# A change to a kernel

A Trainium2 kernel in Tile for eight cores. Each change is traced through the code before it is run; then its result is given, and at the end why.

## The inputs

From the reference program:

~~~python
kernel_name = 'mk_metaformer_d1_conv_nchw2048_r4_c02cf1'
_drawn_inputs = setup_float32
def setup_float32(seed: int=0):
    np.random.seed(seed)
    _w = jnp.asarray
    def _rec_inputs():
        import jax
        import jax.numpy as jnp
        _gk = jax.random.key(0)
        x = -0.0002221 + 1 * jax.random.normal(jax.random.fold_in(_gk, 1), (16, 512, 24, 8), jnp.float32)
        return x
    x = _rec_inputs()
    def _L0_conv_setup():
        import jax, jax.numpy as jnp
        from jax import lax
        import numpy as np
        B, C, H, W = (16, 512, 24, 8)
        CR = C // 8
        key = jax.random.key(0)
        k1, k2, k3, k4 = jax.random.split(key, 4)
        x = jax.random.normal(k1, (B, C, H, W), dtype=jnp.float32)
        fc1_w = jax.random.normal(k2, (CR, C), dtype=jnp.float32) * (1.0 / np.sqrt(C))
        fc2_w = jax.random.normal(k3, (C, CR), dtype=jnp.float32) * (1.0 / np.sqrt(CR))
        sa_w = jax.random.normal(k4, (1, 2, 7, 7), dtype=jnp.float32) * 0.1
        return {'x': x, 'fc1_w': fc1_w, 'fc2_w': fc2_w, 'sa_w': sa_w}
    _L0_conv_all = _L0_conv_setup()
    _L0_conv_in = {k: v for k, v in _L0_conv_all.items() if k in ('fc1_w', 'fc2_w', 'sa_w')}
    del _L0_conv_all
    def _L0_ffn_setup():
        import jax, jax.numpy as jnp
        import numpy as np
        EPS = 1e-05
        def _bitlinear(x, w):
            rms = jax.lax.rsqrt(jnp.maximum(jnp.mean(w * w), EPS))
            w_quant = jnp.clip(jnp.round(w * rms), -1.0, 1.0) / rms
            w_quant = jax.lax.stop_gradient(w_quant - w) + w
            scale = 127.0 / jnp.maximum(jnp.max(jnp.abs(x), axis=-1, keepdims=True), EPS)
            x_quant = jnp.clip(jnp.round(x * scale), -128.0, 127.0) / scale
            x_quant = jax.lax.stop_gradient(x_quant - x) + x
            return jnp.einsum('bsd,fd->bsf', x_quant, w_quant)
        key = jax.random.key(0)
        k1, k2, k3 = jax.random.split(key, 3)
        n_embd, d_ff = (512, 2048)
        B, S = (4, 512)
        x = jax.random.normal(k1, (B, S, n_embd), dtype=jnp.float32)
        w1 = jax.random.normal(k2, (d_ff, n_embd), dtype=jnp.float32) * 0.02
        w2 = jax.random.normal(k3, (n_embd, d_ff), dtype=jnp.float32) * 0.02
        return {'x': x, 'w1': w1, 'w2': w2}
    _L0_ffn_all = _L0_ffn_setup()
    _L0_ffn_in = {k: v for k, v in _L0_ffn_all.items() if k in ('w1', 'w2')}
    del _L0_ffn_all
    return {'x': x, 'L0_conv_fc1_w': _L0_conv_in['fc1_w'], 'L0_conv_fc2_w': _L0_conv_in['fc2_w'], 'L0_conv_sa_w': _L0_conv_in['sa_w'], 'L0_ffn_w1': _L0_ffn_in['w1'], 'L0_ffn_w2': _L0_ffn_in['w2']}
def setup_float32(seed=0):
    import zlib
    import numpy as np
    out = dict(_drawn_inputs(seed))
    spreads = {}
    factors = {}
    for name, (base, spread) in spreads.items():
        noise = np.random.default_rng([zlib.crc32(name.encode()), seed]).standard_normal(out[name].shape)
        drawn = base * np.exp(spread * noise) if base else spread * noise
        out[name] = jnp.asarray(drawn.astype(out[name].dtype))
    for name, factor in factors.items():
        out[name] = (out[name] * factor).astype(out[name].dtype)
    return out
def setup_inputs():
    return {k: jnp.asarray(v).astype(jnp.bfloat16) for k, v in setup_float32(0).items()}
~~~

## The kernel

This version passes the check below.

~~~python
import concourse.bass as bass
from concourse import mybir
from concourse.libnrt import (
    PhysicalAddress,
    get_dma_mask_from_physical,
    logical_to_physical_core_id,
)
from concourse.masks import make_identity
F32 = mybir.dt.float32
BF = mybir.dt.bfloat16
FP16 = mybir.dt.float16
ALU = mybir.AluOpType
ACT = mybir.ActivationFunctionType
AX = mybir.AxisListType
MAGIC = 1536.0
MESH = ("core_a", "core_b", "hbm")
PIECES = {0: [(0, 0, 128), (1, 0, 64)], 1: [(1, 64, 128), (2, 0, 128)]}
def input_shard_spec():
    return {
        "x": (MESH, None, None, None),
        "L0_ffn_w1": (MESH, None),
        "L0_ffn_w2": (None, MESH),
    }
def kernel(tc, ins, outs):
    nc = tc.nc
    x, fc1, fc2, saw = ins["x"], ins["L0_conv_fc1_w"], ins["L0_conv_fc2_w"], ins["L0_conv_sa_w"]
    w1, w2 = ins["L0_ffn_w1"], ins["L0_ffn_w2"]
    out = outs[0]
    V, S, T, G, SY = nc.vector, nc.scalar, nc.tensor, nc.gpsimd, nc.sync
    ET = mybir.EngineType
    with (
        tc.sbuf_pool(name="const", bufs=1) as cp,
        tc.tile_pool(name="dram", bufs=1, space=bass.MemoryType.DRAM) as dp,
        tc.psum_pool(name="ps", bufs=1) as pp,
    ):
        def psA(shape, dt, name):
            return pp.tile(shape, dt, tag="A", bufs=4, name=name)
        def psT(shape, dt, name):
            return pp.tile(shape, dt, tag="T", bufs=2, name=name)
        def psM(shape, dt, name):
            return pp.tile(shape, dt, tag="M", bufs=2, name=name)
        def sb(shape, dt, name):
            return cp.tile(shape, dt, name=name, tag=name, bufs=1)
        sumall = [sb([1, 8, 2], F32, f"sumall{k}") for k in range(2)]
        w1all = [sb([128, 8, 4, 128], BF, f"w1all{i}") for i in range(2)]
        w2all = sb([128, 8, 2, 512], BF, "w2all")
        gath = [[sb([128, 4, 384], BF, f"gath{k}{d}") for d in range(2)] for k in range(4)]
        xs = sb([128, 2, 4, 192], BF, "xs")
        xv = x.rearrange("b (p j) h w -> p b j (h w)", j=4)
        w1r = sb([128, 2, 512], BF, "w1r")
        w2r = sb([128, 4, 256], BF, "w2r")
        fc1r = sb([64, 512], BF, "fc1r")
        fc2r = sb([128, 4, 64], BF, "fc2r")
        pad = sb([94, 15], BF, "pad")
        V.memset(pad[:], 0.0)
        SY.dma_start(out=xs[:, 0], in_=xv[:, 0])
        S.dma_start(out=xs[:, 1], in_=xv[:, 1])
        SY.dma_start(out=w1r[:], in_=w1.rearrange("(i p) c -> p i c", i=2))
        for ch in range(2):
            SY.dma_start(out=pad[ch * 47 + 20:ch * 47 + 27, 4:11], in_=saw[0, ch])
        SY.dma_start(out=fc1r[:], in_=fc1[:, :])
        SY.dma_start(out=fc2r[:], in_=fc2.rearrange("(p j) r -> p j r", j=4))
        cc_cm = tc.collective(
            replica_groups=[list(range(8))],
            shared_outs=[*[t[:] for t in sumall], *[t[:] for t in w1all], w2all[:], *[g[:] for p in gath for g in p]], sems=13)
        cc = cc_cm.__enter__()
        ms_cm = tc.manual_schedule(engines={ET.PE, ET.DVE, ET.Activation, ET.Pool})
        ms_cm.__enter__()
        warm = sb([128, 1], F32, "warm")
        V.memset(warm[:], 0.0)
        S.activation(warm[:], warm[:], ACT.Gelu)
        idb = sb([128, 128], BF, "idb")
        make_identity(nc, idb[:])
        ones = sb([128, 128], F32, "ones")
        V.memset(ones[:], 1.0)
        nhalf = sb([128, 1], F32, "nhalf")
        V.memset(nhalf[:], -0.5)
        eps2 = sb([128, 1], F32, "eps2")
        V.memset(eps2[:], 1e-5)
        phalf = sb([128, 1], F32, "phalf")
        V.memset(phalf[:], 0.5)
        idh = sb([128, 128], FP16, "idh")
        make_identity(nc, idh[:])
        idf = sb([128, 128], F32, "idf")
        G.tensor_copy(idf[:], idb[:])
        rev = sb([96, 96], BF, "rev")
        G.memset(rev[:], 0.0)
        G.affine_select(out=rev[:], in_=rev[:], compare_op=ALU.not_equal, fill=1.0,
                        base=-95, pattern=[[1, 96]], channel_multiplier=1)
        sel = sb([128, 3, 2], BF, "sel")
        V.memset(sel[:], 0.0)
        V.memset(sel[:, 0, 0:1], 1.0)
        V.memset(sel[0:64, 1, 0:1], 1.0)
        V.memset(sel[64:128, 1, 1:2], 1.0)
        V.memset(sel[:, 2, 1:2], 1.0)
        NP = 47 * 15
        pd = dp.tile([94, 15], BF, name="pd")
        SY.dma_start(out=pd[:], in_=pad[:])
        SY.dma_start(out=w2r[:], in_=w2.rearrange("(p j) f -> p j f", j=4))
        traw = []
        for hf in range(2):
            t = sb([96, 2, 360], BF, f"thalf{hf}")
            for ch in range(2):
                src = pd[0:1, 0:1]
                src = bass.AP(tensor=src.tensor, offset=src.offset + ch * NP + hf * 12 * 15,
                              ap=[[15, 12], [1, 8], [1, 353]])
                SY.dma_start(out=t[:, ch, 0:353], in_=src)
            traw.append(t)
        nxt = [sb([128, 512], BF, f"nxt{c}") for c in range(3)]
        xn = [sb([128, 512], BF, f"xn{c}") for c in range(3)]
        px, stt, mv, rs1 = {}, {}, {}, {}
        pT = [pp.tile([128, 2, 384], BF, tag="A", bufs=4, name=f"xnT{h}") for h in range(2)]
        def x_transposes(c, psl, v):
            if c not in px:
                px[c] = (psA if c == 2 else psT)([128, 512], BF, "xp")
            for j in range(4):
                T.transpose(px[c][psl, j * 128:(j + 1) * 128], v[:, j, :], idb[:])
        def ln1_bn(c):
            st = stt[c] = sb([128, 6], F32, f"st{c}")
            V.bn_stats(st[:], px[c][:])
        def ln1_aggr(c):
            m = mv[c] = sb([128, 2], F32, f"mv{c}")
            V.bn_aggr(m[:], stt[c][:])
            S.activation(nxt[c][:], px[c][:], ACT.Identity, scale=-1.0, bias=m[:, 0:1])
        def ln1_rs(c):
            m = mv[c]
            ve = sb([128, 1], F32, f"ve{c}")
            V.tensor_scalar(out=ve[:], in0=m[:, 1:2], scalar1=1e-6, scalar2=None, op0=ALU.add)
            rs1[c] = sb([128, 1], F32, f"rs{c}")
            G.tensor_tensor(out=rs1[c][:], in0=ve[:], in1=nhalf[:], op=ALU.pow)
        def ln1_apply(c):
            V.tensor_scalar(out=xn[c][:], in0=nxt[c][:], scalar1=rs1[c][:], scalar2=-1.0, op0=ALU.mult, op1=ALU.mult)
        def ln1_transposes(c):
            for j in range(4):
                T.transpose(pT[j // 2][:, j % 2, c * 128:(c + 1) * 128], xn[c][:, j * 128:(j + 1) * 128], idb[:])
        ssum = sb([128, 4], F32, "ssum")
        mysum = sb([1, 2, 2], F32, "mysum")
        def sumsq(k, i, w):
            junk = sb([128, 512], BF, f"sqw{k}{i}")
            S.activation(junk[:], w, ACT.Square, accum_out=ssum[:, 2 * k + i:2 * k + i + 1])
        def send_sum(k):
            pm = psM([1, 2], F32, "pm_sum")
            T.matmul(pm[:], lhsT=ones[:, 0:1], rhs=ssum[:, 2 * k:2 * k + 2], start=True, stop=True)
            return pm
        def send_sum2(k, pm):
            S.copy(mysum[:, k, :], pm[:])
            inc = cc.remote_dma_broadcast_einops(sumall[k][:], mysum[:, k, :], remote_sem=cc.sems[k],
                                                 repeat="R p f -> S p R f")
            cc.wait_inc(cc.sems[k], inc, acquire=[sumall[k][:]])
        th = [sb([128, 1], F32, f"th{k}") for k in range(2)]
        th2 = [sb([128, 1], F32, f"th2{k}") for k in range(2)]
        def threshold(k):
            pm = psM([128, 16], F32, "pm_bc")
            T.matmul(pm[:], lhsT=ones[0:1, :], rhs=sumall[k][:].rearrange("o r k -> o (r k)"), start=True, stop=True)
            return pm
        ggs = [sb([128, 1], F32, f"gg{k}") for k in range(2)]
        def threshold2(k, pm, step):
            gg = ggs[k]
            if step == 0:
                V.tensor_reduce(gg[:], pm[:], axis=AX.X, op=ALU.add)
                return
            V.tensor_scalar(out=gg[:], in0=gg[:], scalar1=0.25 / (2048 * 512), scalar2=0.25e-5, op0=ALU.mult, op1=ALU.max)
            G.tensor_tensor(out=th[k][:], in0=gg[:], in1=phalf[:], op=ALU.pow)
        def rms_scale(k):
            G.tensor_scalar(out=th2[k][:], in0=th[k][:], scalar1=2.0, scalar2=0.0, op0=ALU.mult, op1=ALU.add)
        def ternary(k, wt, allt, sem, name, E, mid=None, fill=lambda n: None):
            sh = [128, 4, wt.shape[-1]] if k == 0 else list(wt.shape)
            pos = sb(sh, BF, f"wpos{name}")
            neg = sb(sh, BF, f"wneg{name}")
            q = sb(sh, BF, f"wq{name}")
            fill(0)
            E.tensor_scalar(out=pos[:], in0=wt, scalar1=th[k][:], scalar2=None, op0=ALU.is_gt)
            fill(1)
            E.tensor_scalar(out=neg[:], in0=wt, scalar1=-1.0, scalar2=th[k][:], op0=ALU.mult, op1=ALU.is_gt)
            fill(2)
            if mid:
                mid()
            (V if k else G).tensor_tensor(out=q[:], in0=pos[:], in1=neg[:], op=ALU.subtract)
            fl = allt[:].rearrange("p r a b -> p r (a b)")
            inc = cc.remote_dma_broadcast_einops(fl, q[:].rearrange("p a b -> p (a b)"),
                                                 remote_sem=sem, repeat="R p f -> S p R f")
            cc.wait_inc(sem, inc, acquire=[allt[:]])
        thalf = []
        def conv_compact():
            for hf in range(2):
                tcmp = sb([96, 2, 24, 8], BF, f"tcmp{hf}")
                G.tensor_copy(tcmp[:], traw[hf][:].rearrange("p c (h w) -> p c h w", w=15)[:, :, :, 0:8])
                thalf.append(tcmp[:].rearrange("p c h w -> p c (h w)"))
        tz = {}
        TZ = {"A": (0, 0, 0, 128, 0), "B": (0, 0, 128, 64, 0), "C": (1, 64, 0, 64, 64), "D": (1, 0, 64, 128, 64)}
        for name in "ABCD":
            tz[name] = sb([128, 2, 256], BF, f"tz{name}")
            V.memset(tz[name][:, :, 192 * (1 - TZ[name][0]):192 * (1 - TZ[name][0]) + 64], 0.0)
        def toeplitz(name):
            b, prow, t0, nt, c0 = TZ[name]
            pt = psT([128, 2, 192], BF, "tzp")
            for ch in range(2):
                for hf in range(2):
                    T.matmul(
                        pt[prow:prow + nt, ch, 96 * (1 - hf):96 * (1 - hf) + 96],
                        lhsT=thalf[hf][:, ch, t0:t0 + nt], rhs=rev[:], is_transpose=True)
            S.copy(tz[name][prow:prow + nt, :, c0:c0 + 192], pt[prow:prow + nt, :, :])
        x1 = [sb([128, 512], BF, f"x1_{c}") for c in range(3)]
        xc = [sb([128, 512], BF, f"xc{c}") for c in range(3)]
        avf = [sb([128, 1], F32, f"avf{c}") for c in range(3)]
        mean1 = [sb([128, 1], F32, f"mean1{c}") for c in range(3)]
        yy = [sb([128, 512], BF, f"yy_{c}") for c in range(3)]
        xnT = sb([128, 4, 384], BF, "xnT")
        pool = [sb([128, 4, 2], BF, f"pool{b}") for b in range(2)]
        hs = [sb([64, 1], BF, f"hs{b}") for b in range(2)]
        tca = [sb([128, 512], BF, f"tca{b}") for b in range(2)]
        cak2 = [sb([128, 4], BF, f"cak2{b}") for b in range(2)]
        ssb = [sb([128, 2, 2], BF, f"ssb{b}") for b in range(2)]
        tg = [sb([128, 2], F32, f"tg{b}") for b in range(2)]
        pca = {}
        def at_avg(b):
            pv = psM([128, 4], F32, "pm_avg")
            cs = [c for c, _, _ in PIECES[b]]
            for j in range(4):
                for n, c in enumerate(cs):
                    T.matmul(pv[:, j:j + 1], lhsT=xn[c][:, j * 128:(j + 1) * 128], rhs=sel[:, c, b:b + 1],
                             start=(n == 0), stop=(n == len(cs) - 1))
            S.mul(pool[b][:, :, 0], pv[:], 1.0 / 192.0)
        def at_xnT(b):
            bs = slice(b * 192, (b + 1) * 192)
            for h in range(2):
                S.copy(xnT[:, 2 * h:2 * h + 2, bs], pT[h][:, :, bs])
        fold = sb([128, 4, 168], BF, "fold")
        def at_max_fold(b, step):
            o = b * 192
            if step == 0:
                V.tensor_tensor(out=fold[:, :, 0:96], in0=xnT[:, :, o:o + 96], in1=xnT[:, :, o + 96:o + 192], op=ALU.max)
            elif step == 1:
                V.tensor_tensor(out=fold[:, :, 96:144], in0=fold[:, :, 0:48], in1=fold[:, :, 48:96], op=ALU.max)
            elif step == 2:
                V.tensor_tensor(out=fold[:, :, 144:168], in0=fold[:, :, 96:120], in1=fold[:, :, 120:144], op=ALU.max)
            else:
                V.tensor_reduce(pool[b][:, :, 1], fold[:, :, 144:168], axis=AX.X, op=ALU.max)
        pmx = sb([128, 2, 4], BF, "pmx")
        def at_max0(part, h):
            V.tensor_reduce(pmx[:, part, 2 * h:2 * h + 2], pT[h][:, :, 128 * part:128 + 64 * part], axis=AX.X, op=ALU.max)
        def at_max0_join():
            V.tensor_tensor(out=pool[0][:, :, 1], in0=pmx[:, 0, :], in1=pmx[:, 1, :], op=ALU.max)
        def at_fc1(b):
            ph = psM([64, 2], F32, "pm_h")
            for j in range(4):
                T.matmul(ph[:], lhsT=fc1T[:, j, :], rhs=pool[b][:, j, :], start=(j == 0), stop=(j == 3))
            return ph
        def at_relu(b, ph):
            hr = sb([64, 2], F32, f"hr{b}")
            with nc.allow_low_precision(reason="a sum of two values, rounded once for the matmul"):
                S.activation(hr[:], ph[:], ACT.Relu, accum_out=hs[b][:])
        def at_fc2(b):
            pc = pca[b] = psA([128, 512], F32, "pca")
            T.matmul(pc[:], lhsT=hs[b][:].to_broadcast([64, 128]), rhs=fc2T[:], start=True, stop=True)
            pk = psM([128, 4], F32, "pm_col")
            for j in range(4):
                T.matmul(pk[:, j:j + 1], lhsT=fc2T[:, j * 128:(j + 1) * 128], rhs=hs[b][:], start=True, stop=True)
            S.activation(tca[b][:], pc[:], ACT.Tanh, scale=0.5)
            cak = sb([128, 4], F32, f"cak{b}")
            S.activation(cak[:], pk[:], ACT.Tanh, scale=0.5)
            return cak
        def at_gain(b, cak):
            V.tensor_scalar(out=tca[b][:], in0=tca[b][:], scalar1=1.0, scalar2=None, op0=ALU.add)
            V.tensor_scalar(out=cak2[b][:], in0=cak[:], scalar1=0.5 / 512, scalar2=0.5 / 512, op0=ALU.mult, op1=ALU.add)
        def at_mean(b):
            psv = psM([128, 2], F32, "pm_sv")
            if b == 0:
                cols = [(0, 0, 128), (1, 128, 192)]
            else:
                cols = [(0, 128, 256), (1, 256, 384)]
            for n, k0, k1_ in cols:
                for j in range(4):
                    T.matmul(psv[0:k1_ - k0, n:n + 1], lhsT=xnT[:, j, k0:k1_], rhs=cak2[b][:, j:j + 1], start=(j == 0), stop=(j == 3))
            for n, k0, k1_ in cols:
                S.copy(ssb[b][0:k1_ - k0, 0, n:n + 1], psv[0:k1_ - k0, n:n + 1])
            for n, (c, p0, p1) in enumerate(PIECES[b]):
                S.copy(avf[c][p0:p1, :], psv[p0:p1, n:n + 1])
        def at_y(b):
            for n, (c, p0, p1) in enumerate(PIECES[b]):
                V.tensor_tensor_reduce(out=yy[c][p0:p1, :], in0=tca[b][p0:p1, :], in1=xn[c][p0:p1, :], scale=0.5,
                                       scalar=-3.0e38, op0=ALU.mult, op1=ALU.max,
                                       accum_out=ssb[b][p0:p1, 1, n:n + 1])
        def at_conv(b, n):
            pg = psM([128, 1], F32, "pm_g")
            k = 0
            for ch in range(2):
                for pn, (tn, (c, p0, p1)) in enumerate(zip("AB" if b == 0 else "CD", PIECES[b])):
                    T.matmul(pg[:], lhsT=tz[tn][p0:p1, ch, n * 128:(n + 1) * 128],
                             rhs=ssb[b][p0:p1, ch, pn:pn + 1], start=(k == 0), stop=(k == 3))
                    k += 1
            S.activation(tg[b][:, n:n + 1], pg[:], ACT.Tanh, scale=0.5)
        def at_gate(b, n):
            V.tensor_scalar(out=tg[b][:, n:n + 1], in0=tg[b][:, n:n + 1], scalar1=0.5, scalar2=0.5, op0=ALU.mult, op1=ALU.add)
        def at_center(b, n):
            c, p0, p1 = PIECES[b][n]
            V.tensor_scalar(out=yy[c][p0:p1, :], in0=yy[c][p0:p1, :], scalar1=avf[c][p0:p1, :], scalar2=None, op0=ALU.subtract)
        def at_out(b, n):
            c, p0, p1 = PIECES[b][n]
            V.scalar_tensor_tensor(out=xc[c][p0:p1, :], in0=yy[c][p0:p1, :], scalar=tg[b][p0:p1, n:n + 1],
                                   in1=nxt[c][p0:p1, :], op0=ALU.mult, op1=ALU.subtract)
        def at_res(b, n):
            c, p0, p1 = PIECES[b][n]
            G.tensor_scalar(out=mean1[c][p0:p1, :], in0=avf[c][p0:p1, :], scalar1=tg[b][p0:p1, n:n + 1],
                            scalar2=mv[c][p0:p1, 0:1], op0=ALU.mult, op1=ALU.add)
        def residual(c):
            G.tensor_scalar(out=x1[c][:], in0=xc[c][:], scalar1=mean1[c][:], scalar2=None, op0=ALU.add)
        w1v = [w[:].rearrange("p r j f -> p j r f") for w in w1all]
        q1T = [sb([128, 4, 128], BF, f"q1T{c}") for c in range(3)]
        q2T = [sb([128, 16, 128], BF, f"q2T{c}") for c in range(3)]
        k1 = [sb([128, 1], F32, f"k1{c}") for c in range(3)]
        hm = [sb([128, 8], F32, f"hm{c}") for c in range(3)]
        hmj = [sb([128, 4], F32, f"hmj{c}") for c in range(3)]
        k1a = [sb([128, 1], F32, f"k1a{c}") for c in range(3)]
        hh = [sb([128, 2048], BF, f"h{c}") for c in range(3)]
        def norm2(c, fill=lambda n: None):
            am = sb([128, 4], F32, f"am{c}")
            fill(1)
            V.tensor_reduce(am[:, 0:1], xc[c][:], axis=AX.X, op=ALU.max, apply_absolute_value=True)
            fill(2)
            V.tensor_scalar(out=am[:, 1:2], in0=am[:, 0:1], scalar1=1e-5 * (1e-5 ** 0.5), scalar2=1.0 / 127.0,
                            op0=ALU.max, op1=ALU.mult)
            fill(3)
            V.reciprocal(am[:, 2:3], am[:, 1:2])
            q1 = sb([128, 512], FP16, f"q1{c}")
            V.tensor_scalar(out=q1[:], in0=xc[c][:], scalar1=am[:, 2:3], scalar2=MAGIC, op0=ALU.mult, op1=ALU.add)
            return q1, am
        vsum = [sb([128, 2], F32, f"vs{c}") for c in range(3)]
        def norm2_sq(c):
            sqc = sb([128, 512], BF, f"sqc{c}")
            S.activation(sqc[:], xc[c][:], ACT.Square, accum_out=vsum[c][:, 0:1])
            S.activation(vsum[c][:, 1:2], vsum[c][:, 0:1], ACT.Identity, scale=1.0 / 512.0, bias=eps2[:])
        def norm2_rs(c, am):
            vs = vsum[c]
            G.tensor_tensor(out=k1a[c][:], in0=am[:, 1:2], in1=th2[0][:], op=ALU.mult)
            rs = sb([128, 1], F32, f"rs2{c}")
            G.tensor_tensor(out=rs[:], in0=vs[:, 1:2], in1=nhalf[:], op=ALU.pow)
            return rs
        def fc1_transposes():
            pt = psT([128, 4, 64], BF, "fc1p")
            for j in range(4):
                T.transpose(pt[:, j, :], fc1r[:, j:512:4], idb[0:64, 0:64])
            S.copy(fc1T[:], pt[:])
        def fc2_transposes():
            pt = psT([64, 512], BF, "fc2p")
            for j in range(4):
                T.transpose(pt[:, j * 128:(j + 1) * 128], fc2r[:, j, :], idb[:])
            S.copy(fc2T[:], pt[:])
        fc1T = sb([128, 4, 64], BF, "fc1T")
        fc2T = sb([64, 512], BF, "fc2T")
        w1t = sb([128, 4, 256], BF, "w1t")
        w2t = sb([128, 2, 512], BF, "w2t")
        def w1_transposes():
            pt = psT([128, 4, 256], BF, "w1p")
            for j in range(4):
                for i in range(2):
                    T.transpose(pt[:, j, i * 128:(i + 1) * 128], w1r[:, i, j:512:4], idb[:])
            return pt
        def w2_transposes():
            pt = psA([128, 2, 512], BF, "w2p")
            for j in range(4):
                for i in range(2):
                    T.transpose(pt[:, i, j * 128:(j + 1) * 128], w2r[:, j, i * 128:(i + 1) * 128], idb[:])
            return pt
        def q1_transposes(c, q1):
            for h in range(2):
                pq = psT([128, 2, 128], FP16, "q1p")
                for j in range(2):
                    jj = 2 * h + j
                    T.transpose(pq[:, j, :], q1[:, jj * 128:(jj + 1) * 128], idh[:])
                S.activation(q1T[c][:, 2 * h:2 * h + 2, :], pq[:], ACT.Copy, bias=-MAGIC)
        def k1_scale(c, am, rs):
            G.tensor_tensor(out=k1[c][:], in0=k1a[c][:], in1=rs[:], op=ALU.mult)
        def mm1_group(c, n, mid=None):
            pa = psA([128, 512], F32, "pa")
            for j in range(4):
                T.matmul(pa[:], lhsT=q1T[c][:, j, :], rhs=w1v[n // 2][:, j, 4 * (n % 2):4 * (n % 2) + 4, :], start=(j == 0), stop=(j == 3))
                if mid and j in mid:
                    mid[j]()
            S.activation(hh[c][:, n * 512:(n + 1) * 512], pa[:], ACT.Gelu, scale=k1[c][:])
        def hmax(c, n):
            V.tensor_reduce(hm[c][:, n:n + 1], hh[c][:, n * 512:(n + 1) * 512], axis=AX.X, op=ALU.max, apply_absolute_value=True)
        q2 = [sb([128, 2048], FP16, f"q2{c}") for c in range(3)]
        def quant2(c):
            m = hm[c]
            V.tensor_scalar(out=hmj[c][:], in0=m[:, 0:4], scalar1=1.0 / 127.0, scalar2=1e-5 / 127.0,
                            op0=ALU.mult, op1=ALU.max, accum_out=m[:, 5:6])
            V.reciprocal(m[:, 6:7], m[:, 5:6])
            for hf in range(2):
                hs_ = slice(hf * 1024, (hf + 1) * 1024)
                V.tensor_scalar(out=q2[c][:, hs_], in0=hh[c][:, hs_], scalar1=m[:, 6:7], scalar2=MAGIC, op0=ALU.mult, op1=ALU.add)
            G.tensor_tensor(out=m[:, 7:8], in0=m[:, 5:6], in1=th2[1][:], op=ALU.mult)
        def q2_transposes(c, hf, eng):
            pq = psT([128, 8, 128], FP16, "q2p")
            for k in range(8):
                T.transpose(pq[:, k, :], q2[c][:, (hf * 8 + k) * 128:(hf * 8 + k + 1) * 128], idh[:])
            dst = q2T[c][:, hf * 8:hf * 8 + 8, :]
            if eng is S:
                S.activation(dst, pq[:], ACT.Copy, bias=-MAGIC)
            else:
                V.tensor_scalar(out=dst, in0=pq[:], scalar1=-MAGIC, scalar2=None, op0=ALU.add)
        oT = {(b, hf): sb([128, 2, 192], BF, f"oT{b}{hf}") for b in range(2) for hf in range(2)}
        oo = [sb([128, 512], BF, f"o{c}") for c in range(3)]
        ov = out.rearrange("(r b) (p j) h w -> b p r (j h w)", b=2, j=4)
        def send(b, hf, last=False):
            k = 2 * b + hf
            sems = cc.sems[5 + 2 * k:7 + 2 * k]
            src = oT[b, hf][:].rearrange("p j t -> p (j t)")
            dst = ov[b][:, :, hf * 384:(hf + 1) * 384]
            for arm in tc.SwitchCoreId([ET.Pool, ET.SP, *([ET.Activation] if last else [])], n=256):
                node = arm.node_id_4
                rank = arm.logical % 8
                home = arm.logical - rank
                phys = [logical_to_physical_core_id(home + r, node, trn_type="TRN2") for r in range(8)]
                masks = [get_dma_mask_from_physical(p, phys[0]) for p in phys]
                if rank == 0:
                    cc.wait_entry_barrier(synchronizes=[g[:] for g in gath[k]])
                    SY.dma_start(out=dst[:, 0, :], in_=src)
                    for d, first in ((0, 1), (1, 0)):
                        total = sum(bin(m).count("1") for m in masks[4 * d + first:4 * d + 4])
                        cc.wait_inc(sems[d], total, acquire=[gath[k][d][:]])
                        (S if last and d else SY).dma_start(out=dst[:, 4 * d + first:4 * d + 4, :], in_=gath[k][d][:, first:4, :])
                else:
                    pa = PhysicalAddress.from_phys(phys[0], node_id=node)
                    cc.remote_dma(gath[k][rank // 4][:, rank % 4, :], src, remote_sem=sems[rank // 4], pid=pa.pnc,
                                  routing_id=pa.rid, dma_engine_mask=masks[rank])
        def mm2(c, cs_, mid=None):
            po = psA([128, cs_.stop - cs_.start], F32, "po")
            for k in range(16):
                n, rr = k // 4, k % 4
                T.matmul(po[:], lhsT=q2T[c][:, k, :], rhs=w2all[:, 4 * (n % 2) + rr, n // 2, cs_], start=(k == 0), stop=(k == 15))
                if mid and k in mid:
                    mid[k]()
            V.scalar_tensor_tensor(out=oo[c][:, cs_], in0=po[:], scalar=hm[c][:, 7:8], in1=x1[c][:, cs_], op0=ALU.mult, op1=ALU.add)
        x1T = sb([128, 4, 128], BF, "x1T")
        k2b = sb([128, 128], F32, "k2b")
        def last_x1T():
            pq = psT([128, 4, 128], BF, "x1p")
            for j in range(4):
                T.transpose(pq[:, j, :], x1[2][:, j * 128:(j + 1) * 128], idb[:])
            S.copy(x1T[:], pq[:])
        def last_k2():
            pk = psM([128, 128], F32, "pm_k2")
            T.matmul(pk[:], lhsT=hm[2][:, 7:8].to_broadcast([128, 128]), rhs=idf[:], start=True, stop=True)
            S.copy(k2b[:], pk[:])
        def mm2_last(order, mid=None):
            po = {j: psA([128, 128], F32, "poT") for j, _ in order}
            n_done = 0
            for j, half in order:
                for k in range(8 * half, 8 * half + 8):
                    n, rr = k // 4, k % 4
                    T.matmul(po[j][:], lhsT=w2all[:, 4 * (n % 2) + rr, n // 2, j * 128:(j + 1) * 128], rhs=q2T[2][:, k, :],
                             start=(k == 0), stop=(k == 15))
                    if mid and n_done in mid:
                        mid[n_done]()
                    n_done += 1
                if half == 1:
                    tmp = sb([128, 128], F32, f"otmp{j}")
                    V.tensor_tensor(out=tmp[:], in0=po[j][:], in1=k2b[:], op=ALU.mult)
                    V.tensor_tensor(out=oT[1, j // 2][:, j % 2, 64:192], in0=tmp[:], in1=x1T[:, j, :], op=ALU.add)
        def out_half(c, hf):
            pq = psT([128, 2, 128], BF, "op")
            for j in range(2):
                jj = 2 * hf + j
                T.transpose(pq[:, j, :], oo[c][:, jj * 128:(jj + 1) * 128], idb[:])
            if c == 0:
                S.copy(oT[0, hf][:, :, 0:128], pq[:])
            else:
                S.copy(oT[0, hf][:, :, 128:192], pq[:, :, 0:64])
                S.copy(oT[1, hf][:, :, 0:64], pq[:, :, 64:128])
        H0, H1 = slice(0, 256), slice(256, 512)
        x_transposes(0, slice(0, 128), xs[:, 0, :, 0:128])
        x_transposes(1, slice(0, 64), xs[:, 0, :, 128:192])
        ln1_bn(0)
        x_transposes(1, slice(64, 128), xs[:, 1, :, 0:64])
        x_transposes(2, slice(0, 128), xs[:, 1, :, 64:192])
        sumsq(0, 0, w1r[:, 0])
        ln1_aggr(0)
        ln1_rs(0)
        ln1_bn(1)
        sumsq(0, 1, w1r[:, 1])
        ln1_aggr(1)
        ln1_rs(1)
        ln1_apply(0)
        pt = w1_transposes()
        ln1_transposes(0)
        pm = send_sum(0)
        send_sum2(0, pm)
        ln1_apply(1)
        fc1_transposes()
        ln1_transposes(1)
        S.copy(w1t[:, 0:2], pt[:, 0:2])
        for h in range(2):
            at_max0(0, h)
        for h in range(2):
            at_max0(1, h)
        at_max0_join()
        at_avg(0)
        fc2_transposes()
        ph = at_fc1(0)
        ln1_bn(2)
        at_relu(0, ph)
        cak = at_fc2(0)
        pm = threshold(0)
        ln1_aggr(2)
        threshold2(0, pm, 0)
        ln1_rs(2)
        threshold2(0, pm, 1)
        at_xnT(0)
        S.copy(w1t[:, 2:4], pt[:, 2:4])
        conv_compact()
        ln1_apply(2)
        ln1_transposes(2)
        at_gain(0, cak)
        at_mean(0)
        at_y(0)
        toeplitz("A")
        toeplitz("B")
        at_xnT(1)
        at_avg(1)
        at_conv(0, 0)
        at_conv(0, 1)
        sumsq(1, 0, w2r[:, 0:2].rearrange("p i c -> p (i c)"))
        sumsq(1, 1, w2r[:, 2:4].rearrange("p i c -> p (i c)"))
        pm1 = send_sum(1)
        send_sum2(1, pm1)
        pend = {}
        toeplitz("C")
        toeplitz("D")
        at_center(0, 0)
        ternary(0, w1t[:, :, 0:128], w1all[0], cc.sems[2], "1a", V)
        def gate0():
            at_max_fold(1, 3)
            at_gate(0, 0)
            at_out(0, 0)
            pend["ph"] = at_fc1(1)
            pend["t"] = threshold(1)
            at_relu(1, pend["ph"])
        rms_scale(0)
        ternary(0, w1t[:, :, 128:256], w1all[1], cc.sems[3], "1b", V, gate0, lambda n: at_max_fold(1, n))
        cak = at_fc2(1)
        pt = w2_transposes()
        def fill0(n):
            if n == 1:
                threshold2(1, pend["t"], 0)
            elif n == 2:
                threshold2(1, pend["t"], 1)
                rms_scale(1)
        n2 = norm2(0, fill0)
        norm2_sq(0)
        rs = norm2_rs(0, n2[1])
        k1_scale(0, n2[1], rs)
        at_gate(0, 1)
        at_gain(1, cak)
        busy = psM([128, 512], F32, "busy")
        T.matmul(busy[:], lhsT=idb[:], rhs=xn[0][:], start=True, stop=True)
        T.matmul(busy[:, 0:64], lhsT=idb[:], rhs=xn[0][:, 0:64], start=True, stop=True)
        q1_transposes(0, n2[0])
        at_mean(1)
        S.copy(w2t[:, 0], pt[:, 0])
        at_y(1)
        T.matmul(busy[:, 0:320], lhsT=idb[:], rhs=xn[0][:, 0:320], start=True, stop=True)
        at_center(0, 1)
        at_out(0, 1)
        at_res(0, 0)
        at_res(0, 1)
        residual(0)
        S.copy(w2t[:, 1], pt[:, 1])
        mm1_group(0, 0, {0: lambda: at_conv(1, 0), 3: lambda: at_conv(1, 1)})
        at_center(1, 0)
        at_gate(1, 0)
        at_out(1, 0)
        def fill1(n):
            if n == 3:
                at_center(1, 1)
            elif n == 2:
                at_gate(1, 1)
        n2 = norm2(1, fill1)
        norm2_sq(1)
        rs = norm2_rs(1, n2[1])
        k1_scale(1, n2[1], rs)
        mm1_group(0, 1)
        at_out(1, 1)
        def n2_2():
            pend["n2"] = norm2(2)
        ternary(1, w2t[:], w2all, cc.sems[4], "2", V, n2_2)
        mm1_group(0, 2, {3: lambda: q1_transposes(1, n2[0])})
        mm1_group(0, 3)
        n2 = pend["n2"]
        mm1_group(1, 0)
        mm1_group(1, 1)
        q1_transposes(2, n2[0])
        norm2_sq(2)
        rs = norm2_rs(2, n2[1])
        k1_scale(2, n2[1], rs)
        at_res(1, 0)
        at_res(1, 1)
        residual(1)
        residual(2)
        hmax(0, 0)
        hmax(0, 1)
        hmax(0, 2)
        hmax(0, 3)
        quant2(0)
        mm1_group(1, 2)
        mm1_group(1, 3)
        hmax(1, 0)
        hmax(1, 1)
        mm1_group(2, 0)
        hmax(1, 2)
        mm1_group(2, 1, {1: last_x1T})
        hmax(1, 3)
        quant2(1)
        mm1_group(2, 2)
        q2_transposes(0, 0, S)
        hmax(2, 0)
        mm1_group(2, 3)
        q2_transposes(0, 1, S)
        hmax(2, 1)
        hmax(2, 2)
        hmax(2, 3)
        quant2(2)
        mm2(0, H0, {2: lambda: q2_transposes(1, 0, S), 10: lambda: q2_transposes(1, 1, S)})
        mm2(1, H0, {9: lambda: q2_transposes(2, 0, S), 13: lambda: out_half(0, 0)})
        mm2(0, H1, {8: lambda: (out_half(1, 0), send(0, 0))})
        mm2(1, H1, {6: lambda: out_half(0, 1)})
        mm2_last([(0, 0), (1, 0), (0, 1), (1, 1)],
                 {0: lambda: q2_transposes(2, 1, V), 3: lambda: (out_half(1, 1), send(0, 1)), 12: last_k2})
        send(1, 0)
        mm2_last([(2, 0), (2, 1)])
        mm2_last([(3, 0), (3, 1)])
        send(1, 1, True)
        ms_cm.__exit__(None, None, None)
        cc_cm.__exit__(None, None, None)
~~~

## The check

Each version is built for the chip and then run in the instruction-level simulator with its race detector on. The run must end, and the outputs must be finite and agree with the reference within bounds. A version can fail by a data race, a semaphore race, a deadlock, NaN or inf, wrong values, a read of memory that it has not written, or a refusal by the build. The simulator fills memory that was never written with NaN and refuses most reads of bytes that still belong to an earlier tile. Tile gives a tile its slot at its first write; tiles of one tag take their slots in the order in which the code first writes them, while other ready work may be reordered; a deadlock over slots is found when the kernel is built.

## Change 1, to the kernel above

~~~diff
--- before.py
+++ after.py
@@ -51,13 +51,12 @@
         w2r = sb([128, 4, 256], BF, "w2r")
         fc1r = sb([64, 512], BF, "fc1r")
         fc2r = sb([128, 4, 64], BF, "fc2r")
-        pad = sb([94, 15], BF, "pad")
+        pad = sb([47, 2, 15], BF, "pad")
         V.memset(pad[:], 0.0)
         SY.dma_start(out=xs[:, 0], in_=xv[:, 0])
         S.dma_start(out=xs[:, 1], in_=xv[:, 1])
+        S.dma_start(out=pad[20:27, :, 4:11], in_=saw[0].rearrange("c h w -> h c w"))
         SY.dma_start(out=w1r[:], in_=w1.rearrange("(i p) c -> p i c", i=2))
-        for ch in range(2):
-            SY.dma_start(out=pad[ch * 47 + 20:ch * 47 + 27, 4:11], in_=saw[0, ch])
         SY.dma_start(out=fc1r[:], in_=fc1[:, :])
         SY.dma_start(out=fc2r[:], in_=fc2.rearrange("(p j) r -> p j r", j=4))
         cc_cm = tc.collective(
@@ -93,23 +92,20 @@
         V.memset(sel[0:64, 1, 0:1], 1.0)
         V.memset(sel[64:128, 1, 1:2], 1.0)
         V.memset(sel[:, 2, 1:2], 1.0)
-        NP = 47 * 15
-        pd = dp.tile([94, 15], BF, name="pd")
-        SY.dma_start(out=pd[:], in_=pad[:])
-        SY.dma_start(out=w2r[:], in_=w2.rearrange("(p j) f -> p j f", j=4))
+        pd = dp.tile([47, 30], BF, name="pd")
+        SY.dma_start(out=pd[:], in_=pad[:].rearrange("p c w -> p (c w)"))
         traw = []
         for hf in range(2):
-            t = sb([96, 2, 360], BF, f"thalf{hf}")
-            for ch in range(2):
-                src = pd[0:1, 0:1]
-                src = bass.AP(tensor=src.tensor, offset=src.offset + ch * NP + hf * 12 * 15,
-                              ap=[[15, 12], [1, 8], [1, 353]])
-                SY.dma_start(out=t[:, ch, 0:353], in_=src)
+            t = sb([96, 720], BF, f"thalf{hf}")
+            src = pd[0:1, 0:1]
+            src = bass.AP(tensor=src.tensor, offset=src.offset + hf * 12 * 30, ap=[[30, 12], [1, 8], [1, 713]])
+            SY.dma_start(out=t[:, 0:713], in_=src)
             traw.append(t)
+        SY.dma_start(out=w2r[:], in_=w2.rearrange("(p j) f -> p j f", j=4))
         nxt = [sb([128, 512], BF, f"nxt{c}") for c in range(3)]
         xn = [sb([128, 512], BF, f"xn{c}") for c in range(3)]
         px, stt, mv, rs1 = {}, {}, {}, {}
-        pT = [pp.tile([128, 2, 384], BF, tag="A", bufs=4, name=f"xnT{h}") for h in range(2)]
+        pT = [pp.tile([128, 4, n], BF, tag="A", bufs=4, name=f"xnT{n}") for n in (128, 256)]
         def x_transposes(c, psl, v):
             if c not in px:
                 px[c] = (psA if c == 2 else psT)([128, 512], BF, "xp")
@@ -121,7 +117,8 @@
         def ln1_aggr(c):
             m = mv[c] = sb([128, 2], F32, f"mv{c}")
             V.bn_aggr(m[:], stt[c][:])
-            S.activation(nxt[c][:], px[c][:], ACT.Identity, scale=-1.0, bias=m[:, 0:1])
+        def ln1_neg(c):
+            S.activation(nxt[c][:], px[c][:], ACT.Identity, scale=-1.0, bias=mv[c][:, 0:1])
         def ln1_rs(c):
             m = mv[c]
             ve = sb([128, 1], F32, f"ve{c}")
@@ -129,10 +126,14 @@
             rs1[c] = sb([128, 1], F32, f"rs{c}")
             G.tensor_tensor(out=rs1[c][:], in0=ve[:], in1=nhalf[:], op=ALU.pow)
         def ln1_apply(c):
-            V.tensor_scalar(out=xn[c][:], in0=nxt[c][:], scalar1=rs1[c][:], scalar2=-1.0, op0=ALU.mult, op1=ALU.mult)
+            if c < 2:
+                V.tensor_scalar(out=xn[c][:], in0=px[c][:], scalar1=mv[c][:, 0:1], scalar2=rs1[c][:],
+                                op0=ALU.subtract, op1=ALU.mult)
+            else:
+                V.tensor_scalar(out=xn[c][:], in0=nxt[c][:], scalar1=rs1[c][:], scalar2=-1.0, op0=ALU.mult, op1=ALU.mult)
         def ln1_transposes(c):
             for j in range(4):
-                T.transpose(pT[j // 2][:, j % 2, c * 128:(c + 1) * 128], xn[c][:, j * 128:(j + 1) * 128], idb[:])
+                T.transpose(pT[c > 0][:, j, max(c - 1, 0) * 128:max(c, 1) * 128], xn[c][:, j * 128:(j + 1) * 128], idb[:])
         ssum = sb([128, 4], F32, "ssum")
         mysum = sb([1, 2, 2], F32, "mysum")
         def sumsq(k, i, w):
@@ -163,28 +164,28 @@
             G.tensor_tensor(out=th[k][:], in0=gg[:], in1=phalf[:], op=ALU.pow)
         def rms_scale(k):
             G.tensor_scalar(out=th2[k][:], in0=th[k][:], scalar1=2.0, scalar2=0.0, op0=ALU.mult, op1=ALU.add)
-        def ternary(k, wt, allt, sem, name, E, mid=None, fill=lambda n: None):
+        tern = {}
+        def ternary_cmp(k, wt, name, fill=lambda n: None):
             sh = [128, 4, wt.shape[-1]] if k == 0 else list(wt.shape)
             pos = sb(sh, BF, f"wpos{name}")
             neg = sb(sh, BF, f"wneg{name}")
-            q = sb(sh, BF, f"wq{name}")
+            tern[name] = (pos, neg, sb(sh, BF, f"wq{name}"))
+            V.tensor_scalar(out=pos[:], in0=wt, scalar1=th[k][:], scalar2=None, op0=ALU.is_gt)
             fill(0)
-            E.tensor_scalar(out=pos[:], in0=wt, scalar1=th[k][:], scalar2=None, op0=ALU.is_gt)
+            V.tensor_scalar(out=neg[:], in0=wt, scalar1=-1.0, scalar2=th[k][:], op0=ALU.mult, op1=ALU.is_gt)
             fill(1)
-            E.tensor_scalar(out=neg[:], in0=wt, scalar1=-1.0, scalar2=th[k][:], op0=ALU.mult, op1=ALU.is_gt)
-            fill(2)
-            if mid:
-                mid()
+        def ternary_send(k, allt, sem, name):
+            pos, neg, q = tern[name]
             (V if k else G).tensor_tensor(out=q[:], in0=pos[:], in1=neg[:], op=ALU.subtract)
             fl = allt[:].rearrange("p r a b -> p r (a b)")
             inc = cc.remote_dma_broadcast_einops(fl, q[:].rearrange("p a b -> p (a b)"),
                                                  remote_sem=sem, repeat="R p f -> S p R f")
             cc.wait_inc(sem, inc, acquire=[allt[:]])
         thalf = []
-        def conv_compact():
-            for hf in range(2):
+        def conv_compact(hf):
+            if True:
                 tcmp = sb([96, 2, 24, 8], BF, f"tcmp{hf}")
-                G.tensor_copy(tcmp[:], traw[hf][:].rearrange("p c (h w) -> p c h w", w=15)[:, :, :, 0:8])
+                G.tensor_copy(tcmp[:], traw[hf][:].rearrange("p (h c w) -> p c h w", c=2, w=15)[:, :, :, 0:8])
                 thalf.append(tcmp[:].rearrange("p c h w -> p c (h w)"))
         tz = {}
         TZ = {"A": (0, 0, 0, 128, 0), "B": (0, 0, 128, 64, 0), "C": (1, 64, 0, 64, 64), "D": (1, 0, 64, 128, 64)}
@@ -222,9 +223,8 @@
                              start=(n == 0), stop=(n == len(cs) - 1))
             S.mul(pool[b][:, :, 0], pv[:], 1.0 / 192.0)
         def at_xnT(b):
-            bs = slice(b * 192, (b + 1) * 192)
-            for h in range(2):
-                S.copy(xnT[:, 2 * h:2 * h + 2, bs], pT[h][:, :, bs])
+            for p, t0, t1 in (((0, 0, 128), (1, 128, 192)) if b == 0 else ((1, 192, 384),)):
+                S.copy(xnT[:, :, t0:t1], pT[p][:, :, t0 - 128 * p:t1 - 128 * p])
         fold = sb([128, 4, 168], BF, "fold")
         def at_max_fold(b, step):
             o = b * 192
@@ -237,8 +237,8 @@
             else:
                 V.tensor_reduce(pool[b][:, :, 1], fold[:, :, 144:168], axis=AX.X, op=ALU.max)
         pmx = sb([128, 2, 4], BF, "pmx")
-        def at_max0(part, h):
-            V.tensor_reduce(pmx[:, part, 2 * h:2 * h + 2], pT[h][:, :, 128 * part:128 + 64 * part], axis=AX.X, op=ALU.max)
+        def at_max0(part):
+            V.tensor_reduce(pmx[:, part, :], pT[part][:, :, 0:128 - 64 * part], axis=AX.X, op=ALU.max)
         def at_max0_join():
             V.tensor_tensor(out=pool[0][:, :, 1], in0=pmx[:, 0, :], in1=pmx[:, 1, :], op=ALU.max)
         def at_fc1(b):
@@ -351,7 +351,7 @@
         w1t = sb([128, 4, 256], BF, "w1t")
         w2t = sb([128, 2, 512], BF, "w2t")
         def w1_transposes():
-            pt = psT([128, 4, 256], BF, "w1p")
+            pt = psA([128, 4, 256], BF, "w1p")
             for j in range(4):
                 for i in range(2):
                     T.transpose(pt[:, j, i * 128:(i + 1) * 128], w1r[:, i, j:512:4], idb[:])
@@ -475,25 +475,26 @@
         x_transposes(1, slice(64, 128), xs[:, 1, :, 0:64])
         x_transposes(2, slice(0, 128), xs[:, 1, :, 64:192])
         sumsq(0, 0, w1r[:, 0])
+        sumsq(0, 1, w1r[:, 1])
         ln1_aggr(0)
         ln1_rs(0)
         ln1_bn(1)
-        sumsq(0, 1, w1r[:, 1])
+        pt = w1_transposes()
+        pm = send_sum(0)
+        S.copy(w1t[:, 0:2], pt[:, 0:2])
+        send_sum2(0, pm)
         ln1_aggr(1)
         ln1_rs(1)
         ln1_apply(0)
-        pt = w1_transposes()
+        ln1_neg(0)
+        S.copy(w1t[:, 2:4], pt[:, 2:4])
         ln1_transposes(0)
-        pm = send_sum(0)
-        send_sum2(0, pm)
         ln1_apply(1)
+        ln1_neg(1)
+        ln1_transposes(1)
         fc1_transposes()
-        ln1_transposes(1)
-        S.copy(w1t[:, 0:2], pt[:, 0:2])
-        for h in range(2):
-            at_max0(0, h)
-        for h in range(2):
-            at_max0(1, h)
+        at_max0(0)
+        at_max0(1)
         at_max0_join()
         at_avg(0)
         fc2_transposes()
@@ -504,18 +505,22 @@
         pm = threshold(0)
         ln1_aggr(2)
         threshold2(0, pm, 0)
+        conv_compact(0)
+        threshold2(0, pm, 1)
         ln1_rs(2)
-        threshold2(0, pm, 1)
+        conv_compact(1)
+        ln1_neg(2)
+        ternary_cmp(0, w1t[:, :, 0:128], "1a")
         at_xnT(0)
-        S.copy(w1t[:, 2:4], pt[:, 2:4])
-        conv_compact()
         ln1_apply(2)
-        ln1_transposes(2)
         at_gain(0, cak)
+        ternary_send(0, w1all[0], cc.sems[2], "1a")
         at_mean(0)
         at_y(0)
         toeplitz("A")
         toeplitz("B")
+        at_center(0, 0)
+        ln1_transposes(2)
         at_xnT(1)
         at_avg(1)
         at_conv(0, 0)
@@ -527,17 +532,16 @@
         pend = {}
         toeplitz("C")
         toeplitz("D")
-        at_center(0, 0)
-        ternary(0, w1t[:, :, 0:128], w1all[0], cc.sems[2], "1a", V)
-        def gate0():
-            at_max_fold(1, 3)
-            at_gate(0, 0)
-            at_out(0, 0)
-            pend["ph"] = at_fc1(1)
-            pend["t"] = threshold(1)
-            at_relu(1, pend["ph"])
+        at_max_fold(1, 0)
+        ternary_cmp(0, w1t[:, :, 128:256], "1b", lambda n: at_max_fold(1, n + 1))
+        ternary_send(0, w1all[1], cc.sems[3], "1b")
+        at_max_fold(1, 3)
+        at_gate(0, 0)
+        at_out(0, 0)
+        pend["ph"] = at_fc1(1)
+        pend["t"] = threshold(1)
+        at_relu(1, pend["ph"])
         rms_scale(0)
-        ternary(0, w1t[:, :, 128:256], w1all[1], cc.sems[3], "1b", V, gate0, lambda n: at_max_fold(1, n))
         cak = at_fc2(1)
         pt = w2_transposes()
         def fill0(n):
@@ -581,9 +585,9 @@
         k1_scale(1, n2[1], rs)
         mm1_group(0, 1)
         at_out(1, 1)
-        def n2_2():
-            pend["n2"] = norm2(2)
-        ternary(1, w2t[:], w2all, cc.sems[4], "2", V, n2_2)
+        ternary_cmp(1, w2t[:], "2")
+        pend["n2"] = norm2(2)
+        ternary_send(1, w2all, cc.sems[4], "2")
         mm1_group(0, 2, {3: lambda: q1_transposes(1, n2[0])})
         mm1_group(0, 3)
         n2 = pend["n2"]
~~~

### Trace

1. Hunks in order.
   - `pad` becomes `[47, 2, 15]`, filled by one DMA on `S`.
   - `pd` becomes `[47, 30]`; each `thalf` tile is `[96, 720]` filled by one DMA; the `w2r` load moves later.
   - `pT` is split by token: `[128,4,128]` and `[128,4,256]`, tag A.
   - `ln1_neg` leaves `ln1_aggr`; `ln1_apply` for c<2 reads `px` directly; `ln1_transposes` indices change.
   - `ternary` splits into `ternary_cmp` and `ternary_send`; `conv_compact` takes `hf`.
   - `at_xnT` and `at_max0` are re-indexed; `w1p` moves from tag T to tag A.
   - The main sequence is reordered: w1 path, LN of piece 2, the "1a" send, `at_center(0,0)` and the "1b" block; the "2" block only changes its calls.

2. `pad`. Does the loaded shape match? `saw[0]` is `[2,7,7]`, rearranged to `[7,2,7]`; `pad[20:27, :, 4:11]` is `[7,2,7]`. Both are bf16 and the last dim is contiguous. `V.memset(pad[:], 0.0)` writes every byte first, and Tile orders the DMA after it. `pd` then takes 47 rows of 30, row h holding `c*15+w`.

3. Toeplitz reads. Element e of partition (a,b) lies at `hf*360 + a*30 + b + e`, with e = h*30 + c*15 + w. Does the last trip leave `pd`? hf=1, a=11, b=7, e=712 gives 360+330+7+712 = 1409, and `pd` holds 1410 elements. It ends exactly at the last one. The first trip, hf=0, a=b=0, e=0, is row 0. A middle trip, hf=1, a=3, b=2, h=5, c=1, w=4, gives 360+90+2+150+15+4 = 621, which is row 20, offset 21: channel 1, column 6. The old layout gave row 12+3+5=20, column 2+4=6 of channel 1. They agree.

4. Are unwritten bytes of `t` read? Columns 713..719 are never written. `conv_compact` views `(h c w)` with c=2, w=15, so h=24, and takes w in 0..7; the largest column is 23*30+15+7 = 712. It is written. The operand has the partition plus three dims, partition from dim 0. Both halves are appended, 0 then 1, before `toeplitz("A")`. Closed.

5. `pT` indices. `ln1_transposes`: c=0 writes `pT[0]` columns 0:128; c=1 gives `pT[1]` 0:128; c=2 gives `pT[1]` 128:256. `at_max0(0)` reads `pT[0][:,:,0:128]`, `at_max0(1)` reads `pT[1][:,:,0:64]`: tokens 0..191, batch 0. `at_xnT(0)` copies 0:128 from `pT[0]` and 128:192 from `pT[1]` 0:64; `at_xnT(1)` copies 192:384 from `pT[1]` 64:256. All are written by then, since `ln1_transposes(2)` precedes `at_xnT(1)`. Sizes are 1024 and 2048 bytes, each within a 2 KiB bank.

6. `pT[1]` is read between its two transpose groups. Could the second group destroy c=1's half? The PSUM page of the Trainium skill says a 2-byte transpose overwrites and never accumulates, and that clearing touches bits, not data. Each run of 128 starts at an even offset, so each pair is an aligned word. PE writes and engine reads of one bank are ordered by Tile.

7. Tag A slots, the main suspicion. First writes in code order: `px[2]`, `w1p`, `pT[0]`, `pT[1]`, then `pca[0]`: five tiles on four slots. `px[2]` is last read by `ln1_neg(2)`, on Activation after the Tanh of `pca[0]`. If `pca[0]` had to take the oldest slot, PE would wait for `ln1_neg(2)`, which is queued behind a Tanh waiting for PE: a deadlock. Must it take that slot?

8. `w1p` has only two readers, `S.copy(w1t[:, 0:2], ...)` and `S.copy(w1t[:, 2:4], ...)`, both before `ln1_transposes(0)`, so its slot is free long before `at_fc2(0)`. Tile allocates from a free pool. The version before the change bears that out: its tag T held `w1p` until the second w1t copy after `at_xnT(0)`, yet `fc2p` came earlier as the fifth T tile on two slots. Strict rotation would have put `fc2p` behind a copy that sits later on Activation than `S.copy(fc2T[:], pt[:])`, a cycle. That version builds, so a released slot is taken whatever its age. `pca[0]` takes `w1p`'s slot and the cycle does not form.

9. Later A tiles: `pca[1]` finds `px[2]` released by `ln1_neg(2)`; `w2p` finds `pT[0]`, `pT[1]` or `pca[0]` free. Tag T: `px[0]`, `px[1]`, then `fc1p` after `ln1_neg(0)` and `ln1_neg(1)`; `fc2p` next; the four `tzp` follow with copies straight after. Tag M: `pm_sum` is copied by `send_sum2` early; `pm_bc` is freed by `threshold2(..., 0)`; for k=1, `pm_h` is freed by the Relu, so `pm_col` proceeds while `pm_bc` waits for `fill0`. The bank total stays 4+2+2 = 8.

10. `ln1_apply` for c<2: `(px - mean) * rs`, in0 bf16 in PSUM, both scalars fp32 `[128,1]` in SBUF. That is one PSUM tensor input, and the two pointer scalars share a dtype, as the VectorE page of the Trainium skill requires. It equals `-(mean - px) * rs`. Writers: `mv` from `bn_aggr`, `rs1` from the Pool pow, both earlier. `nxt[c]` is written by `ln1_neg` before `at_out`, and `nxt[2]` before `ln1_apply(2)`.

11. Cross-engine order in the new sequence. DVE: `threshold2` step 0 waits for PE's `threshold(0)`, which waits for the sums of all cores; step 1 feeds Pool; the "1a" compares wait for `th[0]`. Pool in between runs `conv_compact(0)`, waiting only on DMAs. `ln1_rs(2)` has its DVE part before its Pool pow. PE: `at_mean(0)` needs `cak2` (DVE, `at_gain(0, cak)`) and `xnT` (Activation), neither of which needs later PE work. `ln1_transposes(2)` needs `xn[2]`, computed earlier on DVE. No cycle.

12. Collectives. `ternary_send(0, w1all[0], cc.sems[2], "1a")` now comes before `send_sum2(1, pm1)`. Could a wait be met by another transfer? Semaphores 0 to 4 each serve one transfer, destinations are distinct, and all cores run the same order. No core needs a later send to make an earlier one. `w1t` is complete before "1a", and each `q` has its own tile.

13. Data moved by reordering. `at_center(0,0)` now follows `at_mean(0)` (writes `avf`) and `at_y(0)` (writes `yy` and its maximum); its old call is removed, so the subtraction happens once. Fold steps run 0, 1, 2 through `n + 1`, then 3, after `at_xnT(1)`, before `at_fc1(1)`. `rms_scale(0)` precedes `norm2_rs(0, ...)`. `norm2(2)` follows `at_out(1, 1)`. Names `pm`, `pt` and `cak` are each used before rebinding. No call to the old `ternary` remains.

14. Weighing. The riskiest new item is the fifth tag A tile, `pca[0]`, while `px[2]` is still live; `S.copy(w1t[:, 2:4], pt[:, 2:4])` before `ln1_transposes(0)` frees a slot for it. The tightest new access ends at element 1409 of 1410. No step found a fault, so the forecast is that the version passes.

Verdict before the run: it passes the check (chance of passing: 88 in 100).

### Result

The version passed the check.

## Why change 1 passed

A near version deadlocked:

~~~text
concourse.bass_interp.DeadlockException: Deadlock detected!
Tile pca_368 (needed by I-369, InstMatmult from kernel.py::256) is waiting for a slot of tag 'A' of pool 'ps' (bufs=4); all of that tag's slots are held by w1p_350, xnT128_181, xnT256_182, xp_285.
If the tiles on a line above must be live at the same time, raise bufs= for their tag or give some of them another tag.
Core 0, ins I-371, InstMatmult from kernel.py::259 deadlocked waiting for instruction I-369, InstMatmult from kernel.py::256 to start in instruction I-371
Core 0, ins I-372, InstMatmult from kernel.py::259 deadlocked waiting for instruction I-371, InstMatmult from kernel.py::259 to start in instruction I-372
[cut]
~~~

From that version to this one (the hunks that bear on the fault; 3 others are left out):

~~~diff
--- before.py
+++ after.py
@@ -481,11 +480,14 @@
         ln1_rs(0)
         ln1_bn(1)
+        pt = w1_transposes()
+        pm = send_sum(0)
+        S.copy(w1t[:, 0:2], pt[:, 0:2])
+        send_sum2(0, pm)
         ln1_aggr(1)
-        ln1_neg(0)
         ln1_rs(1)
         ln1_apply(0)
+        ln1_neg(0)
+        S.copy(w1t[:, 2:4], pt[:, 2:4])
         ln1_transposes(0)
-        pm = send_sum(0)
-        send_sum2(0, pm)
         ln1_apply(1)
         ln1_neg(1)
@@ -497,5 +499,4 @@
         at_avg(0)
         fc2_transposes()
-        pt = w1_transposes()
         ph = at_fc1(0)
         ln1_bn(2)
@@ -509,6 +510,4 @@
         ln1_rs(2)
         conv_compact(1)
-        S.copy(w1t[:, 0:2], pt[:, 0:2])
-        S.copy(w1t[:, 2:4], pt[:, 2:4])
         ln1_neg(2)
         ternary_cmp(0, w1t[:, :, 0:128], "1a")
~~~

The weak place is tag `A` of pool `ps`, which has four slots and five tiles early on: `px[2]` (`xp`), `w1p`, `pT[0]`, `pT[1]`, then `pca[0]`. `px[2]` is held until `ln1_neg(2)`, and both `pT` tiles are read by `at_xnT(0)`; each of these stands after `at_fc2(0)` on Activation. So `pca[0]` can only take the slot of `w1p`. The line that frees it is `S.copy(w1t[:, 2:4], pt[:, 2:4])`, now before `ln1_transposes(0)` and so before `at_fc2(0)`.

The near version called `w1_transposes()` after `fc2_transposes()` and made both `w1t` copies after `conv_compact(1)`, behind the `S.activation(tca[b][:], pc[:], ACT.Tanh, scale=0.5)` that reads `pca[0]`. Under `manual_schedule` Activation keeps the written order, so the Tanh waits for the matmul, the matmul for a slot, and every release for an Activation instruction behind the Tanh. The message names exactly those holders: `w1p_350, xnT128_181, xnT256_182, xp_285`.

The rule, from the message, is that a tile waits while all its tag's slots are held; that any released slot serves follows from this version building with `xp` still held.

The trace in hindsight. The forecast was right. Steps 7 and 8 decided it: five tag `A` tiles on four slots, with `w1p` released before `pca[0]`. Step 8's free-pool reading also rested on the earlier kernel's tag `T`, where `fc2p` was the fifth tile on two slots while `w1p` was still held; the recount agrees. Step 3's numbers recount to 1409 of 1410 and to row 20, offset 21. The pass settles slot reuse when the kernel is built, and the new `pad` layout in the simulator only; a chip run is not run.

To carry over. When a tile moves to a tag whose slots are nearly all held by long-lived tiles, list the holders at each later first write and check that at least one has its last reader ahead, on its engine's queue, of anything that waits for the new tile.
